# A change to a kernel

A Trainium2 kernel in raw Bass. Each change is traced through the code before it is run; then its result is given, and at the end why.

## The kernel

This version passes the check below. Parts that the changes do not touch are left out, as marked.

~~~python
from contextlib import ExitStack
import numpy as np
import concourse.bass as bass
from concourse import mybir
ALU = mybir.AluOpType
ACT = mybir.ActivationFunctionType
AX = mybir.AxisListType
F32 = mybir.dt.float32
F32R = mybir.dt.float32r
I32 = mybir.dt.int32
BF16 = mybir.dt.bfloat16
P = 128
B, S, D = 4, 512, 256
KD = D // P
TB = S // P
NT = B * TB
UP = 32
RSQRT_MAGIC = 0x5F3759DF
def as32(ap):
    return ap.bitcast(F32)
class Chain:
    def __init__(self, eng, sem):
        self.eng, self.sem, self.n, self.base = eng, sem, 0, 0
    def start(self, base):
        self.n, self.base = 0, base
    def step(self, ins):
        self.n += 1
        ins.then_inc(self.sem, 1)
        self.eng.wait_ge(self.sem, UP + self.base + self.n)
# ... lines 30 to 33 left out
    for _ in range(steps):
# ... lines 35 to 47 left out
class Scope:
    def __init__(self, nc, ctx, tag, sems):
        self.nc, self.ctx, self.tag, self.sems = nc, ctx, tag, sems
    def sb(self, name, shape, dt=F32):
        return self.ctx.enter_context(self.nc.sbuf_tensor(f"{self.tag}_{name}", shape, dt))
    def ps(self, name, shape, dt=F32):
        return self.ctx.enter_context(self.nc.psum_tensor(f"{self.tag}_{name}", shape, dt))
    def sem(self, name):
        return self.sems.of[f"{self.tag}_{name}"]
    def dma_sem(self, name):
        return self.ctx.enter_context(self.nc.semaphore(f"{self.tag}_{name}"))
# ... lines 59 to 65 left out
        last = nc.vector.bn_stats(st[:, i, :], x)
    ch.step(last)
    nc.vector.memset(tmp[:, 0:1], 0.0)
    for i, _ in enumerate(tiles):
        last = nc.vector.bn_aggr(mv[:, i, :], st[:, i, :])
# ... lines 71 to 93 left out
AG = 2 * AH
SA_SEMS = ("split_done", "dve_steps", "xn_ready", "xs_ready", "tp_full", "tp_free_act", "tp_free_dve", "qkv_full",
           "qkv_free", "stacked", "s_full", "max_ready", "exp_ready", "norm_ready", "av_done", "o_free", "y_full",
           "y_added", "v_ready", "later_split", "w_high")
def self_attention(nc, sems, X, ident, later, ctx_dram, w_kv, w_q, x_dram, ln_g, ln_b, q_g, k_g, wqT, wkT, wvT, woT, b_o):
    with ExitStack() as ctx:
        sc = Scope(nc, ctx, "sa", sems)
        w_hi = sc.sb("w_hi", [P, KD, 3 * D], F32R)
        w_lo = sc.sb("w_lo", [P, KD, 3 * D], F32R)
        wo = sc.sb("wo", [P, KD, D])
        g_in = sc.sb("g_in", [P, KD])
# ... lines 105 to 109 left out
        rstd = sc.sb("rstd", [P, NT])
        tmp = sc.sb("tmp", [P, TB * AG])
        xn = sc.sb("xn", [P, TB, D])
        xT = sc.sb("xT", [P, KD, S])
# ... lines 114 to 127 left out
        w_st = prob[:, 0:3, :].rearrange("p a n -> p (a n)").rearrange("p (k n) -> p k n", k=KD)
# ... lines 129 to 135 left out
        loaded, x0_loaded, x_loaded, later_loaded = sc.dma_sem("loaded"), sc.dma_sem("x0_loaded"), sc.dma_sem("x_loaded"), sc.dma_sem("later_loaded")
        later_split = sc.sem("later_split")
        w_high, split_done = sc.sem("w_high"), sc.sem("split_done")
        dve_steps = sc.sem("dve_steps")
        xn_ready, xs_ready = sc.sem("xn_ready"), sc.sem("xs_ready")
        tp_full, tp_free_act, tp_free_dve = sc.sem("tp_full"), sc.sem("tp_free_act"), sc.sem("tp_free_dve")
# ... lines 142 to 145 left out
        y_full, y_added, v_ready = sc.sem("y_full"), sc.sem("y_added"), sc.sem("v_ready")
        N_ST = 3 * AH
        UN = AH * TB
# ... lines 149 to 153 left out
        first = Fills([f for u in sorted(next_fills) for f in next_fills[u]])
        steady = Fills([f for u in range(UN + 3) for f in turns.get(u, []) + next_fills.get(u, [])])
        final = Fills([f for u in range(UN + 3) for f in turns.get(u, [])])
# ... lines 157 to 159 left out
        START = (first, 0, 0, 0)
        block = ctx.enter_context(nc.Block())
        @block.sync
        def _(sp):
# ... lines 164 to 176 left out
            for n in range(3):
                if n > 0:
                    sp.wait_ge(later_split, UP + 2 * n)
                if n < KD:
                    for j in range(2):
                        rows = w_kv[n * P:(n + 1) * P, j * XH * XD:(j + 1) * XH * XD]
# ... lines 183 to 202 left out
        def _(pe):
            def fill(c, f):
# ... lines 205 to 231 left out
            def qkv(i, b):
# ... lines 233 to 235 left out
                for out, c0, n in ((p_qk, 0, 2 * D), (p_v, 2 * D, D)):
                    steps = [(x, w, k) for x, w in ((xh, w_hi), (xh, w_lo), (xl, w_hi)) for k in range(KD)]
# ... lines 238 to 512 left out
XH, XD = 16, 64
# ... lines 514 to 518 left out
XA_SEMS = ("dve_steps", "normed", "ln_normed", "xs_ready", "ls_ready", "bg_full", "bg_act", "rot_ready",
# ... lines 520 to 524 left out
        sc = Scope(nc, ctx, "xw", sems)
# ... lines 526 to 530 left out
def cross_attention(nc, sems, X, ident, weights, ctx_dram, cos, sin, lat_g, lat_b, ctx_g, ctx_b, w_o, b_o):
    with ExitStack() as ctx:
        sc = Scope(nc, ctx, "xa", sems)
        wq, wkv_hi, wkv_lo, cx = weights.wq, weights.wkv_hi, weights.wkv_lo, weights.cx
        wo = sc.sb("wo", [P, XP, D])
        g_in = sc.sb("g_in", [P, 2, KD])
# ... lines 537 to 540 left out
        ones = sc.sb("ones", [P, XD])
        NL = max(CT + TB, NT)
        st = sc.sb("st", [P, NL, 6])
        mv = sc.sb("mv", [P, NL, 2])
        rstd = sc.sb("rstd", [P, NL])
        tmp = sc.sb("tmp", [P, NL])
# ... lines 547 to 559 left out
        spread = sc.sb("spread", [P, 2 * S // P])
# ... lines 561 to 605 left out
        def slot(b, k):
# ... lines 607 to 663 left out
        def _(pe):
            pe.wait_ge(m["pool_steps"], UP + 1)
            def product(out, x, w, halves):
                steps = [(x[i], w[j], k) for i, j in halves for k in range(KD)]
# ... lines 668 to 709 left out
            def scores(b, u):
# ... lines 711 to 714 left out
                for j in range(2):
                    rows = slice(j * XD, (j + 1) * XD)
# ... lines 717 to 853 left out
        def _(dve):
# ... lines 855 to 908 left out
                nc.vector.tensor_tensor(cT_lo[:, :, :], cT[:, :, :], as32(cT_hi[:, :, :]), ALU.subtract).then_inc(m["xs_ready"], 1)
# ... lines 910 to 916 left out
                nc.vector.tensor_tensor(x, p_sum[:, :].rearrange("p (a d) -> p a d", d=D), x, ALU.add).then_inc(m["y_added"], 1)
# ... lines 918 to 926 left out
            def chunk(b, u):
# ... lines 928 to 933 left out
                if c >= 1:
                    if c == 1:
                        dve.wait_ge(m["sum_full"], UP + g - 1)
                        first = ex[:, (u - 1) % 4, :, :]
                    else:
                        dve.wait_ge(m["added"], UP + g * (PC - 1) + c - 1)
                        first = acc[:, p % 2, :, :]
# ... lines 941 to 996 left out
            ch.step(nc.vector.reciprocal(rcp[:, :], p_sum[:, :]))
            divide(b, k)
            for h in range(TB // 2):
                dve.wait_ge(m["y_full"], UP + 2 * b + h + 1)
                t = b * TB + 2 * h
                x = X[:, t:t + 2, :]
                nc.vector.tensor_tensor(x, p_s[:, h, :, 0:D], x, ALU.add).then_inc(m["y_added"], 1)
# ... lines 1004 to 1007 left out
LAT = 128
LP = LH // 2
LG = LH // 4
MASKED = -1e30
KEPT = TB * (TB + 1) // 2 * P
FIRST = [i * (i + 1) // 2 * P for i in range(TB)]
# ... lines 1014 to 1024 stand in the diff
        w_lo = sc.sb("w_lo", [P, KD, D + LAT], F32R)
        u_hi = sc.sb("u_hi", [P, 2 * D], F32R)
        u_lo = sc.sb("u_lo", [P, 2 * D], F32R)
        wo = sc.sb("wo", [P, KD, D])
        g_in = sc.sb("g_in", [P, KD])
        st = sc.sb("st", [P, NT, 6])
        mv = sc.sb("mv", [P, NT, 2])
        rstd = sc.sb("rstd", [P, NT])
        tmp = sc.sb("tmp", [P, NT])
        xn = sc.sb("xn", [P, TB, D])
        xT = sc.sb("xT", [P, KD, S])
        xh = sc.sb("xh", [P, KD, S], F32R)
        xl = sc.sb("xl", [P, KD, S], F32R)
        cT = xT[:, 0, :]
        ch_ = sc.sb("ch", [P, S], F32R)
# ... lines 1040 to 1042 left out
        v_next = xn
# ... lines 1044 to 1049 left out
        nmx = sc.sb("nmx", [P, LH, TB])
        rc = sc.sb("rc", [P, TB, 4])
        prob = sc.sb("prob", [P, NB_P, KEPT])
        pT0 = sc.sb("pT0", [P, 4, 3, S])
        w_st = flat(pT0[:, 0, :, :])[:, 0:KD * (D + LAT)].rearrange("p (k n) -> p k n", k=KD)
        u_st = pT0[:, 1, 0, :]
        pT = [big[:, 0:4 * 3 * S].rearrange("p (h t n) -> p h t n", h=4, t=3), pT0[:, :, :, :]]
# ... lines 1057 to 1062 stand in the diff
        p_s = sc.ps("p_s", [P, NB_S, S])
        p_o = sc.ps("p_o", [P, S])
        m = {n: sc.sem(n) for n in LA_SEMS} | {n: sc.dma_sem(n) for n in LA_DMA_SEMS}
        BANKS = [[(3, 0)], [(2, P), (0, 0)], [(1, 0)]]
        PROJ = [("C", 0), ("Q", 0), ("Q", 1)] + [("KV", i) for i in range(TB)]
        NPJ = len(PROJ)
# ... lines 1069 to 1077 left out
        BANK = {more: {f: i % NB_S for i, f in enumerate(USERS[more])} for more in (False, True)}
        BANK["first"] = {f: i % NB_S for i, f in enumerate(PROJ)}
        assert len(USERS[True]) % NB_S == 0
        turned_rows = [("T", kk) for kk in range(KD)]
        turned_stacks = [("ST", a) for a in range(2 * LP)]
        NORM_AT = {LAG + 9: 0, LAG + 13: 1}
        def fills(more):
            items = []
            for s in range(LH + LAG):
# ... lines 1087 to 1090 left out
                if s in NORM_AT:
                    items += [("N", NORM_AT[s])]
            items += (turned_stacks[0:LP] if more else []) + [("N", 2), ("N", 3)] + (turned_stacks[LP:] if more else [])
            return Fills(items + [("O", 0), ("O", 1)], ("N",))
        first, steady, final = Fills(turned_rows + turned_stacks), fills(True), fills(False)
        def counts(b, more):
            p = steady if more else final
            return p, first.count + b * steady.count, first.act[-1] + b * steady.act[-1], first.dve[-1] + b * steady.dve[-1]
        START = (first, 0, 0, 0)
# ... lines 1100 to 1104 left out
        def _(sp):
            sp.dma_start(w_st[:, :, 0:D], w_q.rearrange("(k p) n -> p k n", p=P)).then_inc(m["loaded"], 16)
            sp.dma_start(w_st[:, :, D:D + LAT], w_dkv.rearrange("(k p) n -> p k n", p=P)).then_inc(m["loaded"], 16)
            sp.dma_start(u_st[:, 0:D], w_uk).then_inc(m["loaded"], 16)
            sp.dma_start(u_st[:, D:2 * D], w_uv).then_inc(m["loaded"], 16)
            with nc.allow_non_contiguous_dma("small vector"):
                sp.dma_start(g_in[:, :], g_dram.rearrange("(k p) -> p k", p=P)).then_inc(m["loaded"], 16)
# ... lines 1112 to 1119 stand in the diff
            nc.gpsimd.memset(v[:, :, :, LD + 1:32], 0.0).then_inc(m["pool_steps"], 1)
            nc.gpsimd.memset(as32(qT[:, :, :]), 0.0).then_inc(m["pool_steps"], 1)
            nc.gpsimd.memset(mask_b[:, :], 0.0).then_inc(m["pool_steps"], 1)
            nc.gpsimd.memset(ident_b[:, :], 0.0).then_inc(m["pool_steps"], 1)
            pool.wait_ge(m["pool_steps"], UP + 5)
            nc.gpsimd.affine_select(out=mask_b[:, :], in_=mask_b[:, :], compare_op=ALU.is_ge, fill=MASKED, base=0,
                                    pattern=[[-1, P]], channel_multiplier=1).then_inc(m["pool_steps"], 1)
            nc.gpsimd.affine_select(out=ident_b[:, :], in_=ident_b[:, :], compare_op=ALU.not_equal, fill=1.0, base=0,
                                    pattern=[[-1, P]], channel_multiplier=1).then_inc(m["pool_steps"], 1)
        @block.tensor
        def _(pe):
            def fill(c, f):
                plan, _, act0, dve0 = c
                n = plan.no[f]
                pe.wait_ge(m["tp_free_act"], UP + act0 + plan.act[max(n - 1, 0)])
                pe.wait_ge(m["tp_free_dve"], UP + dve0 + plan.dve[max(n - 1, 0)])
                return p_tp[:, n % 2, :]
            def emptied(c, f):
                plan, _, act0, dve0 = c
                n = plan.no[f]
                pe.wait_ge(m["tp_free_act"], UP + act0 + plan.act[n + 1])
                pe.wait_ge(m["tp_free_dve"], UP + dve0 + plan.dve[n + 1])
            def turn_rows(c, f, b):
                if f[1] == 0:
                    pe.wait_ge(m["xn_ready"], UP + b + 1)
                bank = fill(c, f)
                for i in range(TB):
                    last = nc.tensor.transpose(bank[:, i * P:(i + 1) * P], xn[:, i, f[1] * P:(f[1] + 1) * P], ident[:, :])
                last.then_inc(m["tp_full"], 1)
            def turn_stack(c, f, b):
# ... lines 1150 to 1155 left out
                last.then_inc(m["tp_full"], 1)
            def project(f, b, bank):
                out = p_s[:, bank, :]
                steps = [(x, w, kk) for x, w in ((xh, w_hi), (xh, w_lo), (xl, w_hi)) for kk in range(KD)]
                if f[0] == "C":
                    pe.wait_ge(m["xs_ready"], UP + b + 1)
# ... lines 1162 to 1176 left out
            def turn_sums(c, g, b):
# ... lines 1178 to 1181 left out
                last.then_inc(m["tp_full"], 1)
            def turn_normed(c, k, b):
                emptied(c, ("N", LG - 1))
                bank = fill(c, ("O", k))
                rows = on[:, :, :, :, :].rearrange("p i g a d -> p i (g a d)")
# ... lines 1187 to 1189 left out
            def attention(b, more):
                c = counts(b, more)
                users = USERS[more]
                def take(f):
                    n = users.index(f)
                    if n >= NB_S:
                        before = users[n - NB_S]
# ... lines 1197 to 1285 left out
        def _(act):
# ... lines 1287 to 1297 left out
            def rows_out(c, b):
                plan, fills0, _, _ = c
                act.wait_ge(m["tp_full"], UP + fills0 + plan.no[("T", 0)] + 1)
                nc.scalar.activation(xT[:, 0, :], p_tp[:, 0, :], ACT.Identity, scale=g_in[:, 0:1]).then_inc(m["tp_free_act"], 1)
# ... lines 1302 to 1376 left out
        def _(dve):
# ... lines 1378 to 1384 left out
            def rows(b):
# ... lines 1386 to 1389 left out
            def rows_out(c):
                plan, fills0, _, _ = c
                dve.wait_ge(m["tp_full"], UP + fills0 + plan.no[("T", 1)] + 1)
                nc.vector.tensor_scalar(xT[:, 1, :], p_tp[:, 1, :], g_in[:, 1:2], None, ALU.mult).then_inc(m["tp_free_dve"], 1)
# ... lines 1394 to 1399 left out
                nc.vector.tensor_tensor(xl[:, :, :], xT[:, :, :], as32(xh[:, :, :]), ALU.subtract).then_inc(m["xs_ready"], 1)
# ... lines 1401 to 1426 left out
            def attention(b, more):
# ... lines 1428 to 1441 left out
                        nc.vector.tensor_copy(pT[h // 4 % 2][:, h % 4, n, c0:S], p_tp[:, plan.bank(("P", h, n)), c0:S]).then_inc(m["tp_free_dve"], 1)
# ... lines 1443 to 1452 left out
                                last = nc.vector.tensor_reduce(nmx[:, s, i:i + 1], p_s[:, BANK[more][("S", s, n)], c0:c0 + nk], AX.X, ALU.max,
                                                               negate=True)
# ... lines 1455 to 1479 left out
                dve.wait_ge(m["y_full"], UP + b + 1)
                dve.wait_ge(m["x2_stored"], 16)
                for i in range(TB):
                    x = flat(tile_of(X, b * TB + i))
                    last = nc.vector.tensor_tensor(x, p_s[:, i // 2, (i % 2) * D:(i % 2 + 1) * D], x, ALU.add)
                last.then_inc(m["y_added"], 1)
                dve.wait_ge(m["y_added"], UP + b + 1)
            ch.start(0)
            rms(0, TB)
            before = ch.n
            rows(0)
            dve.wait_ge(m["loaded"], W_LOADS)
            rows_out(START)
            split_rows(START)
            dve.wait_ge(m["w_high"], UP + 1)
            nc.vector.tensor_tensor(w_lo[:, :, :], w_st, as32(w_hi[:, :, :]), ALU.subtract).then_inc(m["w_split"], 1)
# ... lines 1496 to 1499 left out
            dve.wait_ge(m["pool_steps"], UP + 7)
            stack(0, slice(0, 2))
            for f in turned_stacks:
                stack_out(START, f)
            first_steps, loop_steps = ch.n, ch.n - before - start_extra + LG
            with dve.Fori(0, B - 1) as b:
                ch.start(first_steps + b * loop_steps)
                attention(b, True)
                assert ch.n == loop_steps, (ch.n, loop_steps)
            ch.start(first_steps + (B - 1) * loop_steps)
            attention(B - 1, False)
# ... lines 1511 to 1558 stand in the diff
            with nc.allow_non_contiguous_dma("small vectors"):
# ... lines 1560 to 1601 stand in the diff
            for nb in range(NB):
# ... lines 1603 to 1669 stand in the diff
            xs = [X[:, t, :] for t in range(NT)]
            row_stats(nc, ch, xs, st, mv, tmp)
# ... lines 1672 to 1690 stand in the diff
            for t in range(NT):
                last = nc.vector.max_index(ix[:, t, :], mx[:, t, :], lg[:, t, :])
# ... lines 1693 to 1754 stand in the diff
            last.then_inc(m["final"], 1)
def program(nc, x, w, out, until=9):
    with ExitStack() as ctx:
        X = ctx.enter_context(nc.sbuf_tensor("X", [P, NT, D], F32))
        ident = ctx.enter_context(nc.sbuf_tensor("ident", [P, P], F32))
        id_ready = ctx.enter_context(nc.semaphore("id_ready"))
        stored = ctx.enter_context(nc.semaphore("stored"))
        sems = Semaphores(nc, ctx, [f"{tag}_{n}" for tag, names in (("sa", SA_SEMS), ("xa", XA_SEMS), ("la", LA_SEMS), ("me", ME_SEMS))
                                    for n in names])
        with nc.Block() as block:
            @block.sync
            def _(sp):
                sems.raise_all(sp)
            @block.gpsimd
            def _(pool):
                nc.gpsimd.memset(ident[:, :], 0.0).then_inc(id_ready, 1)
                pool.wait_ge(id_ready, 1)
                nc.gpsimd.affine_select(out=ident[:, :], in_=ident[:, :], compare_op=ALU.not_equal, fill=1.0, base=0,
                                        pattern=[[-1, P]], channel_multiplier=1).then_inc(id_ready, 1)
        shared = ctx.enter_context(ExitStack())
        weights = CrossWeights(nc, shared, sems)
        self_attention(nc, sems, X, ident, weights, w["ctx_1024"], w["L0_xattn_Wkv"], w["L0_xattn_Wq"], x, w["L0_attn_ln_gamma"], w["L0_attn_ln_beta"], w["L0_attn_q_gamma"], w["L0_attn_k_gamma"],
                       w["L0_attn_w_q"], w["L0_attn_w_k"], w["L0_attn_w_v"], w["L0_attn_w_o"], w["L0_attn_b_o"])
        if until >= 2:
            cross_attention(nc, sems, X, ident, weights, w["ctx_1024"], w["L0_xattn_cos"], w["L0_xattn_sin"], w["L0_xattn_ln_lat_g"], w["L0_xattn_ln_lat_b"],
                            w["L0_xattn_ln_ctx_g"], w["L0_xattn_ln_ctx_b"], w["L0_xattn_Wo"],
                            w["L0_xattn_bo"])
# ... lines 1782 to 1791 stand in the diff
            def _(sp):
                sp.dma_start(out.rearrange("b (i p) d -> p (b i) d", p=P), X[:, 0:NT, :]).then_inc(stored, 16)
                sp.wait_ge(stored, 16)
_TRANSPOSED = ("L0_attn_w_q", "L0_attn_w_k", "L0_attn_w_v", "L0_attn_w_o")
def kernel(**inputs):
    import numpy as _np
# ... lines 1798 to 1802 left out
    for name, a in inputs.items():
        a = _np.asarray(a)
        a = _np.ascontiguousarray(a.T if name in _TRANSPOSED else a)
        arrays[f"in_{name}"] = a
        aps[name] = nc.dram_tensor(f"in_{name}", a.shape, _mybir.dt.from_np(a.dtype), kind="ExternalInput").ap()
    out = nc.dram_tensor("out_x", (B, S, D), _mybir.dt.float32, kind="ExternalOutput").ap()
# ... lines 1809 to 1811 left out
~~~

## The check

Each version is built for the chip and then run in the instruction-level simulator with its race detector on. The run must end, and the outputs must be finite and agree with the reference within bounds. A version can fail by a data race, a semaphore race, a deadlock, NaN or inf, wrong values, a read of memory that it has not written, or a refusal by the build. The simulator fills memory that was never written with NaN and refuses most reads of bytes that still belong to an earlier tile.

## Change 1, to the kernel above

~~~diff
--- before.py
+++ after.py
@@ -1014,11 +1014,11 @@
 NB_P = 4
 LAG = 2
 NB_S = 5
-LA_SEMS = ("w_high", "w_split", "u_split", "dve_steps", "pool_steps", "xn_ready", "xs_ready", "tp_full", "tp_free_act", "tp_free_dve",
+LA_SEMS = ("blank_ready", "w_high", "w_split", "u_split", "dve_steps", "pool_steps", "xn_ready", "xs_ready", "tp_full", "tp_free_act", "tp_free_dve",
            "cs_ready", "proj_full", "proj_out", "v_ready", "stacked", "s_full", "max_ready", "exp_ready",
            "av_done", "o_free", "y_full", "y_added")
-LA_DMA_SEMS = ("loaded", "x2_stored")
-def latent_attention(nc, sems, X, ident, x2_dram, g_dram, w_q, w_dkv, w_uk, w_uv, w_o):
+LA_DMA_SEMS = ("loaded", "x2_stored", "rows_blank")
+def latent_attention(nc, sems, X, ident, x2_dram, rows_dram, g_dram, w_q, w_dkv, w_uk, w_uv, w_o):
     with ExitStack() as ctx:
         sc = Scope(nc, ctx, "la", sems)
         w_hi = sc.sb("w_hi", [P, KD, D + LAT], F32R)
@@ -1057,6 +1057,7 @@
         oT = sc.sb("oT", [P, LG, S])
         on = sc.sb("on", [P, TB, LG, 4, LD])
         onT = sc.sb("onT", [P, KD, S])
+        blank = sc.sb("blank", [P, ROW])
         ident_b = sc.sb("ident_b", [P, P], BF16)
         mask_b = sc.sb("mask_b", [P, P], BF16)
         p_tp = sc.ps("p_tp", [P, 2, S])
@@ -1112,8 +1113,13 @@
             sp.dma_start(x2_dram, X[:, :, :]).then_inc(m["x2_stored"], 16)
             sp.wait_ge(m["loaded"], W_LOADS)
             sp.dma_start(wo[:, :, :], w_o.rearrange("(k p) n -> p k n", p=P)).then_inc(m["loaded"], 16)
+            sp.wait_ge(m["blank_ready"], UP + 1)
+            for i in range(SLOT_TILES):
+                sp.dma_start(rows_dram[i * P:(i + 1) * P, :], blank[:, :]).then_inc(m["rows_blank"], 16)
+            sp.wait_ge(m["rows_blank"], 16 * SLOT_TILES)
         @block.gpsimd
         def _(pool):
+            nc.gpsimd.memset(blank[:, :], 0.0).then_inc(m["blank_ready"], 1)
             pool.wait_ge(m["w_high"], UP + 1)
             nc.gpsimd.tensor_tensor(u_lo[:, :], u_st, as32(u_hi[:, :]), ALU.subtract).then_inc(m["u_split"], 1)
             nc.gpsimd.memset(v[:, :, :, LD:LD + 1], 1.0).then_inc(m["pool_steps"], 1)
@@ -1511,48 +1517,64 @@
 NE, EH = 8, 512
 EC = EH // P
 NB = NT // TB
-ME_SEMS = ("dve_steps", "iota_ready", "xn_ready", "tp_full", "tp_free", "ts_ready", "lg_full", "diff_ready",
-           "ediff_ready", "comb_ready", "x2_added", "combT_full", "combT_ready", "w_split", "h_full", "silu_ready", "h_ready",
-           "y_full", "y_added", "final")
-ME_DMA_SEMS = ("loaded", "comb_stored", "stored", "x2_loaded", "w_loaded")
-def experts(nc, sems, X, ident, x2_dram, g_dram, gate_w, w1, w2, comb_dram, out):
+SLOT_TILES = 2 * NT + NE - 1
+ROW = D + 2
+NX = 6
+ME_SEMS = ("dve_steps", "iota_ready", "masks_ready", "xn_ready", "tp_full", "tp_free", "lg_full", "diff_ready",
+           "ediff_ready", "scaled", "copied", "chosen", "ranked", "slots_ready", "tiles_ready", "x2_added", "x_turned", "t_ready", "h_full", "silu_ready",
+           "h_turned", "hT_ready", "y_full", "y_ready", "dest_ready", "final")
+ME_DMA_SEMS = ("loaded", "stored", "x2_loaded", "w_loaded", "scattered", "rows_loaded", "y_scattered", "y_loaded")
+def experts(nc, sems, X, ident, x2_dram, rows_dram, g_dram, gate_w, w1, w2, out):
     with ExitStack() as ctx:
         sc = Scope(nc, ctx, "me", sems)
-        T = NT * P
+        N = SLOT_TILES
         g_in = sc.sb("g_in", [P, KD])
         gate = sc.sb("gate", [P, KD, NE])
         st = sc.sb("st", [P, NT, 6])
         mv = sc.sb("mv", [P, NT, 2])
         rstd = sc.sb("rstd", [P, NT])
         tmp = sc.sb("tmp", [P, NT])
-        t_hi = sc.sb("t_hi", [P, KD, T], F32R)
-        t_lo = sc.sb("t_lo", [P, KD, T], F32R)
         lg = sc.sb("lg", [P, NT, NE])
         mx = sc.sb("mx", [P, NT, NE])
         ix = sc.sb("ix", [P, NT, NE], mybir.dt.uint32)
         top = sc.sb("top", [P, NT, 2])
         gt = sc.sb("gt", [P, 3, NT])
         num = sc.sb("num", [P, NE])
+        starts = sc.sb("starts", [P, N])
+        before = sc.sb("before", [P, P])
+        ones = sc.sb("ones", [P, P])
+        lower = sc.sb("lower", [P, NE, NE])
         oh = sc.sb("oh", [P, 2, NT, NE])
-        comb = sc.sb("comb", [P, NT, NE])
-        combT = sc.sb("combT", [P, P])
-        w_st = sc.sb("w_st", [P, 2, KD * EH])
-        w_hi = sc.sb("w_hi", [P, 2, 2, KD * EH], F32R)
-        w_lo = sc.sb("w_lo", [P, 2, 2, KD * EH], F32R)
-        cb = sc.sb("cb", [P, 2, T])
-        sg = sc.sb("sg", [P, 2, S])
-        h_hi = sc.sb("h_hi", [P, 2, EC, S], F32R)
-        h_lo = sc.sb("h_lo", [P, 2, EC, S], F32R)
-        xn = cb[:, :, :].rearrange("p a (t d) -> p (a t) d", d=D)
-        tT0 = sc.sb("tT0", [P, KD, S])
-        tT = [tT0, sg]
+        chosen = sc.sb("chosen", [P, NT, NE])
+        place = sc.sb("place", [P, NT, NE])
+        size = sc.sb("size", [P, NE])
+        size_i = sc.sb("size_i", [P, NE], I32)
+        first = sc.sb("first", [P, NE])
+        spread = sc.sb("spread", [P, NE, NE])
+        slot = sc.sb("slot", [P, 2, NT])
+        slot_i = sc.sb("slot_i", [P, 2, NT], I32)
+        reached = sc.sb("reached", [P, N, NE])
+        expert = sc.sb("expert", [P, N])
+        expert_i = sc.sb("expert_i", [P, N], I32)
+        xe = sc.sb("xe", [P, 2, NT, ROW])
+        tT = sc.sb("tT", [P, 2, KD, S])
+        w1s = sc.sb("w1s", [P, NE, KD, EH])
+        w2s = sc.sb("w2s", [P, NE, EC, D])
+        xt = sc.sb("xt", [P, NX, ROW])
+        dest = sc.sb("dest", [P, 4, 1], I32)
+        xT = sc.sb("xT", [P, 2, KD, P])
+        h = sc.sb("h", [P, 2, EH])
+        hT = sc.sb("hT", [P, 2, EH])
+        y = sc.sb("y", [P, 4, D])
         x2 = sc.sb("x2", [P, NT, D])
-        p_h = sc.ps("p_h", [P, 4, S])
-        p_y = sc.ps("p_y", [P, 2, 2, S])
+        y_in = [w1s[:, 0:4, :, :].rearrange("p e k n -> p (e k n)").rearrange("p (t d) -> p t d", d=D),
+                w1s[:, 4:8, :, :].rearrange("p e k n -> p (e k n)").rearrange("p (t d) -> p t d", d=D)]
+        y_dram = nc.dram_tensor("routed", [1 + 2 * NT * P, D], F32).ap()
+        p_t = sc.ps("p_t", [P, 2, S])
+        p_h = sc.ps("p_h", [P, 2, S])
+        p_ht = sc.ps("p_ht", [P, 2, S])
+        p_y = sc.ps("p_y", [P, 2, S])
         m = {n: sc.sem(n) for n in ME_SEMS} | {n: sc.dma_sem(n) for n in ME_DMA_SEMS}
-        w_loaded = m["w_loaded"]
-        cb_loaded = [sc.dma_sem(f"cb_loaded{i}") for i in range(2)]
-        NC = NB * EC
         block = ctx.enter_context(nc.Block())
         @block.sync
         def _(sp):
@@ -1560,42 +1582,64 @@
                 sp.dma_start(g_in[:, :], g_dram.rearrange("(k p) -> p k", p=P)).then_inc(m["loaded"], 16)
                 sp.dma_start(gate[:, :, :], gate_w.rearrange("(k p) n -> p k n", p=P)).then_inc(m["loaded"], 16)
             sp.dma_start(x2[:, :, :], x2_dram).then_inc(m["x2_loaded"], 16)
-            sp.wait_ge(m["combT_ready"], UP + 1)
-            sp.dma_start(comb_dram.rearrange("e (t n) -> t e n", n=P), combT[:, :]).then_inc(m["comb_stored"], 16)
-            sp.wait_ge(m["comb_stored"], 16)
-            with sp.Fori(0, NE // 2) as ep:
-                for j in range(2):
-                    sp.wait_ge(m["h_ready"], UP + ep * 2 * NC - (1 - j) * NC)
-                    sp.dma_start(cb[:, j, :], comb_dram[bass.ds(2 * ep + j, 1), :].broadcast_to([P, T])).then_inc(cb_loaded[j], 16)
+            for e in range(NE):
+                sp.dma_start(w1s[:, e, :, :], w1[e].rearrange("(k p) n -> p k n", p=P)).then_inc(m["w_loaded"], 16)
+                sp.dma_start(w2s[:, e, :, :], w2[e].rearrange("(k p) n -> p k n", p=P)).then_inc(m["w_loaded"], 16)
+            sp.wait_ge(m["scattered"], 16 * 2 * NT)
+            for i in range(N):
+                if i >= NX:
+                    sp.wait_ge(m["x_turned"], UP + i - NX + 1)
+                    sp.wait_ge(m["dest_ready"], UP + i - NX + 1)
+                    sp.wait_ge(m["y_ready"], UP + i - NX + 1)
+                sp.dma_start(xt[:, i % NX, :], rows_dram[i * P:(i + 1) * P, :]).then_inc(m["rows_loaded"], 16)
+            sp.wait_ge(m["h_full"], UP + N)
+            sp.wait_ge(m["y_scattered"], 16 * N)
+            for j in range(2):
+                sp.dma_start(y_in[j], y_dram[1 + j * NT * P:1 + (j + 1) * NT * P, :].rearrange("(t p) d -> p t d", p=P)).then_inc(m["y_loaded"], 16)
             sp.wait_ge(m["final"], UP + 1)
             sp.dma_start(out.rearrange("b (i p) d -> p (b i) d", p=P), X[:, 0:NT, :]).then_inc(m["stored"], 16)
             sp.wait_ge(m["stored"], 16)
         @block.gpsimd
         def _(pool):
             nc.gpsimd.iota(num[:, :], [[1, NE]], base=0, channel_multiplier=0, allow_small_or_imprecise_dtypes=True).then_inc(m["iota_ready"], 1)
-            with pool.Fori(0, NE) as e:
-                pool.wait_ge(m["w_split"], UP + e)
-                pool.dma_start(w_st[:, 0, :].rearrange("p (k n) -> p k n", k=KD),
-                               w1[bass.ds(e, 1), :, :].rearrange("e (k p) n -> p (e k) n", p=P)).then_inc(w_loaded, 16)
-                pool.dma_start(w_st[:, 1, :].rearrange("p (k n) -> p k n", k=EC),
-                               w2[bass.ds(e, 1), :, :].rearrange("e (k p) n -> p (e k) n", p=P)).then_inc(w_loaded, 16)
+            nc.gpsimd.iota(starts[:, :], [[P, N]], base=0, channel_multiplier=0, allow_small_or_imprecise_dtypes=True).then_inc(m["iota_ready"], 1)
+            for j in range(2):
+                nc.gpsimd.iota(xe[:, j, :, D], [[P, NT]], base=1 + j * NT * P, channel_multiplier=1, allow_small_or_imprecise_dtypes=True)\
+                    .then_inc(m["iota_ready"], 1)
+            nc.gpsimd.memset(ones[:, :], 1.0).then_inc(m["masks_ready"], 1)
+            nc.gpsimd.memset(before[:, :], 1.0).then_inc(m["masks_ready"], 1)
+            pool.wait_ge(m["masks_ready"], UP + 2)
+            nc.gpsimd.affine_select(out=before[:, :], in_=before[:, :], compare_op=ALU.is_ge, fill=0.0, base=-1,
+                                    pattern=[[1, P]], channel_multiplier=-1).then_inc(m["masks_ready"], 1)
+            pool.wait_ge(m["iota_ready"], UP + 4)
+            pool.wait_ge(m["slots_ready"], UP + 1)
+            pool.wait_ge(m["copied"], UP + NT)
+            for t in range(NT):
+                for j in range(2):
+                    pool.indirect_dma_start(rows_dram[:, :], bass.IndirectOffsetOnAxis(ap=slot_i[:, j, t:t + 1], axis=0),
+                                            xe[:, j, t, :], None).then_inc(m["scattered"], 16)
+            for i in range(N):
+                pool.wait_ge(m["y_ready"], UP + i + 1)
+                pool.wait_ge(m["dest_ready"], UP + i + 1)
+                pool.indirect_dma_start(y_dram[:, :], bass.IndirectOffsetOnAxis(ap=dest[:, i % 4, :], axis=0),
+                                        y[:, i % 4, :], None).then_inc(m["y_scattered"], 16)
         @block.tensor
         def _(pe):
             pe.wait_ge(m["loaded"], 32)
             def turn(nb):
                 pe.wait_ge(m["xn_ready"], UP + nb + 1)
                 for k in range(KD):
-                    if nb > 1:
-                        pe.wait_ge(m["tp_free"], UP + KD * (nb - 2) + k + 1)
+                    if nb > 0:
+                        pe.wait_ge(m["tp_free"], UP + KD * (nb - 1) + k + 1)
                     for i in range(TB):
-                        last = nc.tensor.transpose(p_y[:, nb % 2, k, i * P:(i + 1) * P], xn[:, nb * TB + i, k * P:(k + 1) * P], ident[:, :])
+                        last = nc.tensor.transpose(p_t[:, k, i * P:(i + 1) * P], xe[:, 0, nb * TB + i, k * P:(k + 1) * P], ident[:, :])
                     last.then_inc(m["tp_full"], 1)
             def logits(nb):
                 pe.wait_ge(m["tp_free"], UP + KD * (nb + 1))
                 for i in range(TB):
                     t = nb * TB + i
                     for k in range(KD):
-                        last = nc.tensor.matmul(p_h[:, 2, t * NE:(t + 1) * NE], tT[nb % 2][:, k, i * P:(i + 1) * P], gate[:, k, :],
+                        last = nc.tensor.matmul(p_h[:, 0, t * NE:(t + 1) * NE], tT[:, nb % 2, k, i * P:(i + 1) * P], gate[:, k, :],
                                                 start=(k == 0), stop=(k == KD - 1))
                 last.then_inc(m["lg_full"], 1)
             turn(0)
@@ -1603,67 +1647,104 @@
                 if nb + 1 < NB:
                     turn(nb + 1)
                 logits(nb)
-            pe.wait_ge(m["comb_ready"], UP + 1)
-            nc.tensor.transpose(p_h[:, 3, 0:P], comb[:, :, :].rearrange("p t e -> p (t e)"), ident[:, :]).then_inc(m["combT_full"], 1)
-            pe.wait_ge(m["combT_ready"], UP + 1)
-            pe.wait_ge(m["ts_ready"], UP + NB)
-            def weights(j):
-                return [w[:, j, 0, :].rearrange("p (k n) -> p k n", k=KD) for w in (w_hi, w_lo)], \
-                       [w[:, j, 1, :].rearrange("p (k n) -> p k n", k=EC) for w in (w_hi, w_lo)]
-            def hidden(ep, j, nb, c):
-                (w1h, w1l), _ = weights(j)
-                r = nb * EC + c
-                pe.wait_ge(m["silu_ready"], UP + ep * 2 * NC + j * NC + r - 3)
-                steps = [(w, x, k) for w, x in ((w1h, t_hi), (w1l, t_hi), (w1h, t_lo)) for k in range(KD)]
-                for n, (w, x, k) in enumerate(steps):
-                    last = nc.tensor.matmul(p_h[:, r % 4, :], w[:, k, c * P:(c + 1) * P], x[:, k, nb * S:(nb + 1) * S],
-                                            start=(n == 0), stop=(n == len(steps) - 1))
+            pe.wait_ge(m["masks_ready"], UP + 3)
+            pe.wait_ge(m["chosen"], UP + 1)
+            rows = chosen[:, :, :].rearrange("p t e -> p (t e)")
+            nc.tensor.matmul(p_y[:, 0, 0:NT * NE], before[:, :], rows, start=True, stop=False)
+            for d in range(1, NT):
+                nc.tensor.matmul(p_y[:, 0, d * NE:NT * NE], ones[:, :], rows[:, 0:(NT - d) * NE], start=False, stop=(d == NT - 1))
+            for t in range(NT):
+                last = nc.tensor.matmul(p_y[:, 1, 0:NE], ones[:, :], rows[:, t * NE:(t + 1) * NE], start=(t == 0), stop=(t == NT - 1))
+            last.then_inc(m["ranked"], 1)
+            def turn_rows(i):
+                pe.wait_ge(m["rows_loaded"], 16 * (i + 1))
+                if i >= 2:
+                    pe.wait_ge(m["t_ready"], UP + i - 1)
+                for k in range(KD):
+                    last = nc.tensor.transpose(p_t[:, i % 2, k * P:(k + 1) * P], xt[:, i % NX, k * P:(k + 1) * P], ident[:, :])
+                last.then_inc(m["x_turned"], 1)
+            def hidden(i):
+                e = pe.value_load(expert_i[0:1, i:i + 1], min_val=0, max_val=NE - 1)
+                pe.wait_ge(m["t_ready"], UP + i + 1)
+                if i >= 2:
+                    pe.wait_ge(m["silu_ready"], UP + i - 1)
+                for k in range(KD):
+                    last = nc.tensor.matmul(p_h[:, i % 2, :], xT[:, i % 2, k, :], w1s[:, bass.ds(e, 1), k, :].rearrange("p e n -> p (e n)"),
+                                            start=(k == 0), stop=(k == KD - 1))
                 last.then_inc(m["h_full"], 1)
-            def back(ep, j, nb):
-                _, (w2h, w2l) = weights(j)
-                blocks = ep * 2 * NB + j * NB + nb
-                pe.wait_ge(m["h_ready"], UP + blocks * EC + EC)
-                pe.wait_ge(m["y_added"], UP + blocks - 1)
-                for i in range(TB):
-                    steps = [(x, w, c) for c in range(EC) for x, w in ((h_hi, w2h), (h_hi, w2l), (h_lo, w2h))]
-                    for n, (x, w, c) in enumerate(steps):
-                        last = nc.tensor.matmul(p_y[:, nb % 2, i // 2, (i % 2) * D:(i % 2 + 1) * D], x[:, nb % 2, c, i * P:(i + 1) * P],
-                                                w[:, c, :], start=(n == 0), stop=(n == len(steps) - 1))
+                return e
+            def turn_hidden(i):
+                pe.wait_ge(m["silu_ready"], UP + i + 1)
+                if i >= 2:
+                    pe.wait_ge(m["hT_ready"], UP + i - 1)
+                for c in range(EC):
+                    last = nc.tensor.transpose(p_ht[:, i % 2, c * P:(c + 1) * P], h[:, i % 2, c * P:(c + 1) * P], ident[:, :])
+                last.then_inc(m["h_turned"], 1)
+            def back(i, e):
+                pe.wait_ge(m["hT_ready"], UP + i + 1)
+                if i >= 2:
+                    pe.wait_ge(m["y_ready"], UP + i - 1)
+                for c in range(EC):
+                    last = nc.tensor.matmul(p_y[:, i % 2, 0:D], hT[:, i % 2, c * P:(c + 1) * P], w2s[:, bass.ds(e, 1), c, :].rearrange("p e n -> p (e n)"),
+                                            start=(c == 0), stop=(c == EC - 1))
                 last.then_inc(m["y_full"], 1)
-            def pair(ep, first):
-                for n in range(2 * NB):
-                    j, nb = divmod(n, NB)
-                    if nb == 0:
-                        pe.wait_ge(m["w_split"], UP + 2 * ep + j + 1)
-                    for c in range(EC):
-                        hidden(ep, j, nb, c)
-                    if n > 0:
-                        back(ep, *divmod(n - 1, NB))
-                    elif not first:
-                        back(ep - 1, 1, NB - 1)
-            pair(0, True)
-            with pe.Fori(1, NE // 2) as ep:
-                pair(ep, False)
-            back(NE // 2 - 1, 1, NB - 1)
+            pe.wait_ge(m["tiles_ready"], UP + 1)
+            pe.wait_ge(m["w_loaded"], 16 * 2 * NE)
+            turn_rows(0)
+            e = [hidden(0)]
+            turn_rows(1)
+            for i in range(N):
+                if i + 1 < N:
+                    e.append(hidden(i + 1))
+                turn_hidden(i)
+                if i > 0:
+                    back(i - 1, e[i - 1])
+                if i + 2 < N:
+                    turn_rows(i + 2)
+            back(N - 1, e[N - 1])
         @block.scalar
         def _(act):
             act.wait_ge(m["loaded"], 32)
+            act.wait_ge(m["scaled"], UP + 1)
             for nb in range(NB):
                 if nb > 1:
                     act.wait_ge(m["lg_full"], UP + nb - 1)
-                    act.wait_ge(m["ts_ready"], UP + nb - 1)
                 for k in range(KD):
                     act.wait_ge(m["tp_full"], UP + KD * nb + k + 1)
-                    nc.scalar.activation(tT[nb % 2][:, k, :], p_y[:, nb % 2, k, :], ACT.Identity, scale=g_in[:, k:k + 1]).then_inc(m["tp_free"], 1)
+                    nc.scalar.activation(tT[:, nb % 2, k, :], p_t[:, k, :], ACT.Identity, scale=g_in[:, k:k + 1]).then_inc(m["tp_free"], 1)
+            for t in range(NT):
+                nc.scalar.activation(xe[:, 1, t, 0:D], X[:, t, :], ACT.Copy, scale=rstd[:, t:t + 1]).then_inc(m["copied"], 1)
             act.wait_ge(m["diff_ready"], UP + 1)
             nc.scalar.activation(gt[:, 2, :], gt[:, 1, :], ACT.Exp).then_inc(m["ediff_ready"], 1)
-            act.wait_ge(m["combT_full"], UP + 1)
-            nc.scalar.activation(combT[:, :], p_h[:, 3, 0:P], ACT.Copy).then_inc(m["combT_ready"], 1)
-            with act.Fori(0, NE // 2) as ep:
-                for r in range(2 * NC):
-                    act.wait_ge(m["h_full"], UP + ep * 2 * NC + r + 1)
-                    act.wait_ge(m["h_ready"], UP + ep * 2 * NC + r - 1)
-                    nc.scalar.activation(sg[:, r % 2, :], p_h[:, r % 4, :], ACT.Silu).then_inc(m["silu_ready"], 1)
+            def rows_out(i):
+                act.wait_ge(m["x_turned"], UP + i + 1)
+                if i >= 2:
+                    act.wait_ge(m["h_full"], UP + i - 1)
+                for k in range(KD):
+                    last = nc.scalar.activation(xT[:, i % 2, k, :], p_t[:, i % 2, k * P:(k + 1) * P], ACT.Identity, scale=g_in[:, k:k + 1])
+                last.then_inc(m["t_ready"], 1)
+            def hidden_out(i):
+                act.wait_ge(m["h_full"], UP + i + 1)
+                if i >= 2:
+                    act.wait_ge(m["h_turned"], UP + i - 1)
+                nc.scalar.activation(h[:, i % 2, :], p_h[:, i % 2, :], ACT.Silu).then_inc(m["silu_ready"], 1)
+            def back_out(i):
+                act.wait_ge(m["y_full"], UP + i + 1)
+                act.wait_ge(m["dest_ready"], UP + i + 1)
+                if i >= 4:
+                    act.wait_ge(m["y_scattered"], 16 * (i - 3))
+                nc.scalar.activation(y[:, i % 4, :], p_y[:, i % 2, 0:D], ACT.Copy, scale=xt[:, i % NX, D + 1:D + 2]).then_inc(m["y_ready"], 1)
+            rows_out(0)
+            hidden_out(0)
+            rows_out(1)
+            for i in range(N):
+                if i + 1 < N:
+                    hidden_out(i + 1)
+                if i > 0:
+                    back_out(i - 1)
+                if i + 2 < N:
+                    rows_out(i + 2)
+            back_out(N - 1)
         @block.vector
         def _(dve):
             ch = Chain(dve, m["dve_steps"])
@@ -1672,19 +1753,19 @@
             ch.step(nc.vector.tensor_tensor(tmp[:, :], mv[:, :, 0], mv[:, :, 0], ALU.mult))
             ch.step(nc.vector.scalar_tensor_tensor(mv[:, :, 1], mv[:, :, 1], 1e-6, tmp[:, :], ALU.add, ALU.add))
             newton_rsqrt(nc, ch, rstd[:, :], mv[:, :, 1], tmp[:, :], None)
+            nc.vector.memset(tmp[:, 0:1], 0.0).then_inc(m["scaled"], 1)
             for t in range(NT):
-                last = nc.vector.tensor_scalar(xn[:, t, :], xs[t], rstd[:, t:t + 1], None, ALU.mult)
+                last = nc.vector.tensor_scalar(xe[:, 0, t, 0:D], xs[t], rstd[:, t:t + 1], None, ALU.mult)
                 if t % TB == TB - 1:
                     last.then_inc(m["xn_ready"], 1)
-            for nb in range(NB):
-                dve.wait_ge(m["tp_free"], UP + KD * (nb + 1))
-                c = slice(nb * S, (nb + 1) * S)
-                ch.step(nc.vector.tensor_copy(t_hi[:, :, c], tT[nb % 2][:, :, :]))
-                nc.vector.tensor_tensor(t_lo[:, :, c], tT[nb % 2][:, :, :], as32(t_hi[:, :, c]), ALU.subtract).then_inc(m["ts_ready"], 1)
             dve.wait_ge(m["x2_loaded"], 16)
-            dve.wait_ge(m["iota_ready"], UP + 1)
+            dve.wait_ge(m["copied"], UP + NT)
+            nc.vector.tensor_tensor(X[:, :, :], X[:, :, :], x2[:, :, :], ALU.add).then_inc(m["x2_added"], 1)
+            dve.wait_ge(m["iota_ready"], UP + 4)
+            nc.vector.tensor_tensor(lower[:, :, :], num[:, :].unsqueeze(2).broadcast_to([P, NE, NE]),
+                                    num[:, :].unsqueeze(1).broadcast_to([P, NE, NE]), ALU.is_gt)
             dve.wait_ge(m["lg_full"], UP + NB)
-            ch.step(nc.vector.tensor_copy(lg[:, :, :], p_h[:, 2, 0:NT * NE].rearrange("p (t e) -> p t e", e=NE)))
+            ch.step(nc.vector.tensor_copy(lg[:, :, :], p_h[:, 0, 0:NT * NE].rearrange("p (t e) -> p t e", e=NE)))
             for t in range(NT):
                 last = nc.vector.max(mx[:, t, :], lg[:, t, :])
             ch.step(last)
@@ -1693,62 +1774,52 @@
             nc.vector.tensor_tensor(gt[:, 1, :], mx[:, :, 1], mx[:, :, 0], ALU.subtract).then_inc(m["diff_ready"], 1)
             ch.step(nc.vector.memset(tmp[:, :], 0.0))
             ch.step(nc.vector.tensor_copy(top[:, :, :], ix[:, :, 0:2]))
-            dve.wait_ge(m["ediff_ready"], UP + 1)
-            ch.step(nc.vector.tensor_scalar_add(tmp[:, :], gt[:, 2, :], 1.0))
-            ch.step(nc.vector.reciprocal(gt[:, 0, :], tmp[:, :]))
-            nc.vector.tensor_tensor(gt[:, 1, :], gt[:, 2, :], gt[:, 0, :], ALU.mult)
             for j in range(2):
                 last = nc.vector.tensor_tensor(oh[:, j, :, :], num[:, :].unsqueeze(1).broadcast_to([P, NT, NE]),
                                                top[:, :, j:j + 1].broadcast_to([P, NT, NE]), ALU.is_equal)
             ch.step(last)
+            nc.vector.tensor_tensor(chosen[:, :, :], oh[:, 0, :, :], oh[:, 1, :, :], ALU.add).then_inc(m["chosen"], 1)
+            dve.wait_ge(m["ediff_ready"], UP + 1)
+            ch.step(nc.vector.tensor_scalar_add(tmp[:, :], gt[:, 2, :], 1.0))
+            ch.step(nc.vector.reciprocal(gt[:, 0, :], tmp[:, :]))
+            nc.vector.tensor_copy(xe[:, 0, :, D + 1], gt[:, 0, :])
+            nc.vector.tensor_tensor(xe[:, 1, :, D + 1], gt[:, 2, :], gt[:, 0, :], ALU.mult)
+            dve.wait_ge(m["ranked"], UP + 1)
+            ch.step(nc.vector.tensor_scalar(size_i[:, :], p_y[:, 1, 0:NE], float(P - 1), None, ALU.add))
+            ch.step(nc.vector.tensor_scalar(size_i[:, :], size_i[:, :], P.bit_length() - 1, None, ALU.arith_shift_right))
+            ch.step(nc.vector.tensor_scalar(size[:, :], size_i[:, :], 1.0, float(P), ALU.max, ALU.mult))
+            ch.step(nc.vector.tensor_tensor(spread[:, :, :], lower[:, :, :], size[:, :].unsqueeze(1).broadcast_to([P, NE, NE]), ALU.mult))
+            ch.step(nc.vector.tensor_reduce(first[:, :], spread[:, :, :], AX.X, ALU.add))
+            ch.step(nc.vector.tensor_tensor(place[:, :, :], p_y[:, 0, 0:NT * NE].rearrange("p (t e) -> p t e", e=NE),
+                                            first[:, :].unsqueeze(1).broadcast_to([P, NT, NE]), ALU.add))
             for j in range(2):
-                last = nc.vector.tensor_tensor(oh[:, j, :, :], oh[:, j, :, :], gt[:, j, :].unsqueeze(2).broadcast_to([P, NT, NE]), ALU.mult)
+                last = nc.vector.tensor_tensor(oh[:, j, :, :], oh[:, j, :, :], place[:, :, :], ALU.mult)
             ch.step(last)
-            nc.vector.tensor_tensor(comb[:, :, :], oh[:, 0, :, :], oh[:, 1, :, :], ALU.add).then_inc(m["comb_ready"], 1)
-            def split_weights(e, ep, j):
-                dve.wait_ge(w_loaded, 32 * (e + 1))
-                dve.wait_ge(m["y_full"], UP + ep * 2 * NB - (1 - j) * NB)
-                ch.step(nc.vector.tensor_copy(w_hi[:, j, :, :], w_st[:, :, :]))
-                nc.vector.tensor_tensor(w_lo[:, j, :, :], w_st[:, :, :], as32(w_hi[:, j, :, :]), ALU.subtract).then_inc(m["w_split"], 1)
-            def add(ep, j, nb):
-                dve.wait_ge(m["y_full"], UP + ep * 2 * NB + j * NB + nb + 1)
-                xb = X[:, nb * TB:(nb + 1) * TB, :]
-                nc.vector.tensor_tensor(xb, p_y[:, nb % 2, :, :].rearrange("p a (c d) -> p (a c) d", d=D), xb, ALU.add).then_inc(m["y_added"], 1)
-            def pair(ep, first, more):
-                for j in range(2):
-                    dve.wait_ge(cb_loaded[j], 16 * ep + 16)
-                    for nb in range(NB):
-                        for c in range(EC):
-                            r = j * NC + nb * EC + c
-                            dve.wait_ge(m["silu_ready"], UP + ep * 2 * NC + r + 1)
-                            s = sg[:, r % 2, :]
-                            ch.step(nc.vector.tensor_tensor(s, s, cb[:, j, nb * S:(nb + 1) * S], ALU.mult))
-                            dve.wait_ge(m["y_full"], UP + ep * 2 * NB + j * NB + nb - 1)
-                            ch.step(nc.vector.tensor_copy(h_hi[:, nb % 2, c, :], s))
-                            nc.vector.tensor_tensor(h_lo[:, nb % 2, c, :], s, as32(h_hi[:, nb % 2, c, :]), ALU.subtract).then_inc(m["h_ready"], 1)
-                            dve.wait_ge(m["h_ready"], UP + ep * 2 * NC + r + 1)
-                        if nb > 0:
-                            add(ep, j, nb - 1)
-                        elif j > 0:
-                            add(ep, j - 1, NB - 1)
-                        elif not first:
-                            add(ep - 1, 1, NB - 1)
-                        if nb == 1 and (j == 0 or more):
-                            split_weights(2 * ep + j + 1, ep + j, 1 - j)
-            split_weights(0, 0, 0)
-            nc.vector.tensor_tensor(X[:, :, :], X[:, :, :], x2[:, :, :], ALU.add).then_inc(m["x2_added"], 1)
+            ch.step(nc.vector.tensor_reduce(slot[:, :, :], oh[:, :, :, :], AX.X, ALU.add))
+            nc.vector.tensor_copy(slot_i[:, :, :], slot[:, :, :]).then_inc(m["slots_ready"], 1)
+            ch.step(nc.vector.tensor_tensor(reached[:, :, :], starts[:, :].unsqueeze(2).broadcast_to([P, N, NE]),
+                                            first[:, :].unsqueeze(1).broadcast_to([P, N, NE]), ALU.is_ge))
+            ch.step(nc.vector.tensor_reduce(expert[:, :], reached[:, :, :], AX.X, ALU.add))
+            nc.vector.tensor_scalar(expert_i[:, :], expert[:, :], 1.0, None, ALU.subtract).then_inc(m["tiles_ready"], 1)
+            def routes(i):
+                dve.wait_ge(m["rows_loaded"], 16 * (i + 1))
+                if i >= 4:
+                    dve.wait_ge(m["y_scattered"], 16 * (i - 3))
+                    dve.wait_ge(m["y_ready"], UP + i - 3)
+                nc.vector.tensor_copy(dest[:, i % 4, :], xt[:, i % NX, D:D + 1]).then_inc(m["dest_ready"], 1)
+            def hidden_turned(i):
+                dve.wait_ge(m["h_turned"], UP + i + 1)
+                if i >= 2:
+                    dve.wait_ge(m["y_full"], UP + i - 1)
+                nc.vector.tensor_copy(hT[:, i % 2, :], p_ht[:, i % 2, :]).then_inc(m["hT_ready"], 1)
+            for i in range(N):
+                routes(i)
+                hidden_turned(i)
+            dve.wait_ge(m["y_loaded"], 16)
             dve.wait_ge(m["x2_added"], UP + 1)
-            START = ch.n
-            pair(0, True, True)
-            STEPS = ch.n - START
-            with dve.Fori(1, NE // 2 - 1) as ep:
-                ch.start(START + ep * STEPS)
-                pair(ep, False, True)
-                assert ch.n == STEPS, (ch.n, STEPS)
-            ch.start(START + (NE // 2 - 1) * STEPS)
-            pair(NE // 2 - 1, False, False)
-            add(NE // 2 - 1, 1, NB - 1)
-            dve.wait_ge(m["y_added"], UP + NE * NB)
+            ch.step(nc.vector.tensor_tensor(X[:, :, :], X[:, :, :], y_in[0], ALU.add))
+            dve.wait_ge(m["y_loaded"], 32)
+            ch.step(nc.vector.tensor_tensor(X[:, :, :], X[:, :, :], y_in[1], ALU.add))
             layer_norm_stats(nc, ch, xs, st, mv, rstd, tmp, 1e-5)
             for t in range(NT):
                 last = nc.vector.tensor_scalar(xs[t], xs[t], mv[:, t, 0:1], rstd[:, t:t + 1], ALU.subtract, ALU.mult)
@@ -1782,10 +1853,10 @@
         shared.close()
         if until >= 3:
             x2_dram = nc.dram_tensor("x2", [P, NT, D], F32).ap()
-            latent_attention(nc, sems, X, ident, x2_dram, w["L0_ffn_g1"], w["L0_ffn_Wq"], w["L0_ffn_Wdkv"], w["L0_ffn_Wuk"], w["L0_ffn_Wuv"], w["L0_ffn_Wo"])
+            rows_dram = nc.dram_tensor("rows", [SLOT_TILES * P, ROW], F32).ap()
+            latent_attention(nc, sems, X, ident, x2_dram, rows_dram, w["L0_ffn_g1"], w["L0_ffn_Wq"], w["L0_ffn_Wdkv"], w["L0_ffn_Wuk"], w["L0_ffn_Wuv"], w["L0_ffn_Wo"])
         if until >= 4:
-            comb_dram = nc.dram_tensor("comb", [NE, NT * P], F32).ap()
-            experts(nc, sems, X, ident, x2_dram, w["L0_ffn_g2"], w["L0_ffn_gate_w"], w["L0_ffn_w1"], w["L0_ffn_w2"], comb_dram, out)
+            experts(nc, sems, X, ident, x2_dram, rows_dram, w["L0_ffn_g2"], w["L0_ffn_gate_w"], w["L0_ffn_w1"], w["L0_ffn_w2"], out)
             return
         with nc.Block() as block:
             @block.sync
~~~

### Trace

1. The diff, in order.
 - LA: semaphore `blank_ready`, DMA semaphore `rows_blank`, tile `blank` [128, 258], and 39 DMAs of zeros into `rows_dram`; Pool gets a memset in front.
 - ME constants and lists: `SLOT_TILES = 39`, `ROW = 258`, `NX = 6`; new semaphores; `comb`, `t_hi/t_lo`, `h_hi/h_lo` and `cb` go, with their waits.
 - ME memory: `xe`, resident `w1s`/`w2s`, ring `xt` (6), `dest` and `y` (4), `xT`, `h`, `hT` (2), `y_in` over `w1s`, DRAM `routed`; PSUM `p_t`, `p_h`, `p_ht`, `p_y`, two banks each.
 - Sync: weight loads, 39 row loads on `rows_loaded`, two loads on `y_loaded`.
 - Pool: iotas, masks, 32 scatters on `scattered`, 39 scatters on `y_scattered`.
 - PE, ACT, DVE: rank matmuls, slot arithmetic, a pipeline over 39 tiles.
 - Program: `rows_dram` replaces `comb_dram`.

2. Space. `xe` 33024, `w1s` 32768, `w2s` 32768, `x2` 16384, `X` 16384, `tT` 8192, `xt` 6192, `h`+`hT`+`y` 12288, `xT` 2048, `reached` 1248 bytes; the rest is a few KiB. The sum is near 165 KiB, well under 208. PSUM is 4 × 2 = 8 banks, exactly full. `y_in[j]` spans 4·2·512 = 4096 floats = 16·256, which fits.

3. Blank rows. `blank` is memset before `blank_ready` reaches UP+1; all 39·128 rows are written, and sync waits 16·39, the full total. Later scatters therefore land on written rows. Padding rows hold destination 0 and gate 0, and row 0 of `routed` is never read back.

4. Ranks and slots. `before[p, f]` is 1 where f − p − 1 ≥ 0, so the matmul counts earlier tokens in a tile. The matmuls d = 1..15 add tile t−d to tile t under one `start=True` over the whole 128 columns, so `has_written` is set for every column added to. `size` becomes max(ceil(n/128), 1)·128; at most 32 + 7 = 39 tiles are needed. `first[e]` sums sizes of lower experts through `lower`. `expert_i` is the count of reached starts minus 1, in 0..7. The values come out right.

5. Early hand-offs. ACT reads `rstd` after `scaled`; DVE updates `X` after `copied` reaches UP+16. `p_t[k]` is refilled after `tp_free` of block nb−1. `tT[nb % 2]` waits `lg_full` UP+nb−1. `p_h` bank 0 holds logits until DVE copies them; PE then waits `tiles_ready`. Column D comes from Pool iotas with a wait for all four; column D+1 from DVE before `slots_ready`, with several completed `ch.step`s between. Closed.

6. Does the pipeline hang? PE: turn 0, hidden 0, turn 1, then i=0: hidden 1 (`t_ready` 2), turn_hidden 0 (`silu_ready` 1), turn 2 (`t_ready` 1). ACT runs rows_out 0, hidden_out 0, rows_out 1, hidden_out 1, rows_out 2 (`h_full` 1), hidden_out 2, back_out 0. DVE at i=4 waits `y_scattered` 16 and `y_ready` 1, both made by tile 0 alone. Sync at i=6 waits `x_turned`, `dest_ready` and `y_ready` at 1. At i=38, back_out 38 waits `y_scattered` 560, tile 34's. Every wait looks backwards, so there is no cycle.

7. Slot reuse. `xT[i%2]` waits `h_full` i−1, `h[i%2]` `h_turned` i−1, `hT[i%2]` `y_full` i−1, `p_y[i%2]` `y_ready` i−1, `p_ht[i%2]` `hT_ready` i−1. All counts are made by one in-order engine each and name tile i−2. `y_in` overwrites `w1s` after `h_full` UP+39. These close.

8. Are the DMA counts as sound? Sync issues `xt` loads 0..5 with nothing between them, all `.then_inc(m["rows_loaded"], 16)`. PE's turn_rows(0) waits `16 * (i + 1)` = 16 while up to 96 can arrive. The Trainium skill's DMA page says a DMA posts its 16 as separate engine completions, that completion is not FIFO per issuing engine, and that with two DMAs in flight on one semaphore such a wait can pass before the earlier one has landed. Load 1's early increments can fill up load 0's count. PE then transposes `xt[:, 0, :]` too early, and DVE's routes(0) reads column D likewise. In a middle trip, i=20, load 20 is issued once tile 14 is finished, so loads 15..20 may overlap, and the wait for 16·16 has the same flaw. For the last tile the wait is 16·39, the full total, and is sound.

9. Is there another line that orders these loads? The conditions for i ≥ 6 limit the ring only to six in flight. None makes load i+1 wait for load i. The neighbouring unchanged code does so: sync waits `loaded` at `W_LOADS` before issuing `wo` on that semaphore, and the removed code used a separate `cb_loaded[j]` per slot.

10. The same form elsewhere: `y_loaded` has two loads issued together and DVE waits 16 for `y_in[0]`. `y_scattered` gets scatter i while i−1..i−3 can be in flight, and ACT and DVE wait 16·(i−3) before overwriting `y` and `dest`. `scattered` is awaited only at its total 512, which is sound.

11. Could a data race come first? The 32 scatters into `rows_dram` hit distinct rows. The `routed` scatters may overlap on row 0 from several padding tiles, and nothing orders these writes; whether that counts depends on how indirect destinations are compared, and padding falls at each expert's tail. It is possible and comes after the first `rows_loaded` wait.

12. Weighing: arithmetic, space and liveness hold. The earliest fault is the intermediate wait on `rows_loaded`, which increments of different loads can meet, at the very first tile and on every input. The unordered data reads follow from it, and row 0 is second. The forecast is a semaphore race.

Verdict before the run: it fails with a semaphore race (chance of passing: 20 in 100).

### Result

The version failed with a semaphore race.

~~~text
SemaphoreRace: DVE (I-18438) waits for semaphore $213 me_rows_loaded >= 16, which can be met by SP (I-15027) (incremented it to 16) and also by SP (I-15032) (incremented it to 96): on hardware the wait may pass after either.
~~~

## Why change 1 failed

Another version passed the same check. Against the failing version (the hunks that bear on the fault; 3 others are left out):

~~~diff
--- before.py
+++ after.py
@@ -1523,7 +1523,7 @@
 ME_SEMS = ("dve_steps", "iota_ready", "masks_ready", "xn_ready", "tp_full", "tp_free", "lg_full", "diff_ready",
            "ediff_ready", "scaled", "copied", "chosen", "ranked", "slots_ready", "tiles_ready", "x2_added", "x_turned", "t_ready", "h_full", "silu_ready",
            "h_turned", "hT_ready", "y_full", "y_ready", "dest_ready", "final")
-ME_DMA_SEMS = ("loaded", "stored", "x2_loaded", "w_loaded", "scattered", "rows_loaded", "y_scattered", "y_loaded")
+ME_DMA_SEMS = ("loaded", "stored", "x2_loaded", "w_loaded", "scattered")
 def experts(nc, sems, X, ident, x2_dram, rows_dram, g_dram, gate_w, w1, w2, out):
     with ExitStack() as ctx:
         sc = Scope(nc, ctx, "me", sems)
@@ -1569,12 +1570,15 @@
         x2 = sc.sb("x2", [P, NT, D])
         y_in = [w1s[:, 0:4, :, :].rearrange("p e k n -> p (e k n)").rearrange("p (t d) -> p t d", d=D),
                 w1s[:, 4:8, :, :].rearrange("p e k n -> p (e k n)").rearrange("p (t d) -> p t d", d=D)]
-        y_dram = nc.dram_tensor("routed", [1 + 2 * NT * P, D], F32).ap()
+        y_dram = nc.dram_tensor("routed", [N * P + 2 * NT * P, D], F32).ap()
         p_t = sc.ps("p_t", [P, 2, S])
         p_h = sc.ps("p_h", [P, 2, S])
         p_ht = sc.ps("p_ht", [P, 2, S])
         p_y = sc.ps("p_y", [P, 2, S])
         m = {n: sc.sem(n) for n in ME_SEMS} | {n: sc.dma_sem(n) for n in ME_DMA_SEMS}
+        rows_loaded = [sc.dma_sem(f"rows_loaded{i}") for i in range(NX)]
+        y_scattered = [sc.dma_sem(f"y_scattered{i}") for i in range(4)]
+        y_loaded = [sc.dma_sem(f"y_loaded{i}") for i in range(2)]
         block = ctx.enter_context(nc.Block())
         @block.sync
         def _(sp):
@@ -1591,11 +1595,12 @@
                     sp.wait_ge(m["x_turned"], UP + i - NX + 1)
                     sp.wait_ge(m["dest_ready"], UP + i - NX + 1)
                     sp.wait_ge(m["y_ready"], UP + i - NX + 1)
-                sp.dma_start(xt[:, i % NX, :], rows_dram[i * P:(i + 1) * P, :]).then_inc(m["rows_loaded"], 16)
+                sp.dma_start(xt[:, i % NX, :], rows_dram[i * P:(i + 1) * P, :]).then_inc(rows_loaded[i % NX], 16)
             sp.wait_ge(m["h_full"], UP + N)
-            sp.wait_ge(m["y_scattered"], 16 * N)
+            for i in range(4):
+                sp.wait_ge(y_scattered[i], 16 * len(range(i, N, 4)))
             for j in range(2):
-                sp.dma_start(y_in[j], y_dram[1 + j * NT * P:1 + (j + 1) * NT * P, :].rearrange("(t p) d -> p t d", p=P)).then_inc(m["y_loaded"], 16)
+                sp.dma_start(y_in[j], y_dram[(N + j * NT) * P:(N + (j + 1) * NT) * P, :].rearrange("(t p) d -> p t d", p=P)).then_inc(y_loaded[j], 16)
             sp.wait_ge(m["final"], UP + 1)
             sp.dma_start(out.rearrange("b (i p) d -> p (b i) d", p=P), X[:, 0:NT, :]).then_inc(m["stored"], 16)
             sp.wait_ge(m["stored"], 16)
@@ -1622,7 +1628,7 @@
                 pool.wait_ge(m["y_ready"], UP + i + 1)
                 pool.wait_ge(m["dest_ready"], UP + i + 1)
                 pool.indirect_dma_start(y_dram[:, :], bass.IndirectOffsetOnAxis(ap=dest[:, i % 4, :], axis=0),
-                                        y[:, i % 4, :], None).then_inc(m["y_scattered"], 16)
+                                        y[:, i % 4, :], None).then_inc(y_scattered[i % 4], 16)
         @block.tensor
         def _(pe):
             pe.wait_ge(m["loaded"], 32)
@@ -1657,7 +1663,7 @@
                 last = nc.tensor.matmul(p_y[:, 1, 0:NE], ones[:, :], rows[:, t * NE:(t + 1) * NE], start=(t == 0), stop=(t == NT - 1))
             last.then_inc(m["ranked"], 1)
             def turn_rows(i):
-                pe.wait_ge(m["rows_loaded"], 16 * (i + 1))
+                pe.wait_ge(rows_loaded[i % NX], 16 * (i // NX + 1))
                 if i >= 2:
                     pe.wait_ge(m["t_ready"], UP + i - 1)
                 for k in range(KD):
@@ -1732,7 +1738,7 @@
                 act.wait_ge(m["y_full"], UP + i + 1)
                 act.wait_ge(m["dest_ready"], UP + i + 1)
                 if i >= 4:
-                    act.wait_ge(m["y_scattered"], 16 * (i - 3))
+                    act.wait_ge(y_scattered[i % 4], 16 * (i // 4))
                 nc.scalar.activation(y[:, i % 4, :], p_y[:, i % 2, 0:D], ACT.Copy, scale=xt[:, i % NX, D + 1:D + 2]).then_inc(m["y_ready"], 1)
             rows_out(0)
             hidden_out(0)
@@ -1802,11 +1808,11 @@
             ch.step(nc.vector.tensor_reduce(expert[:, :], reached[:, :, :], AX.X, ALU.add))
             nc.vector.tensor_scalar(expert_i[:, :], expert[:, :], 1.0, None, ALU.subtract).then_inc(m["tiles_ready"], 1)
             def routes(i):
-                dve.wait_ge(m["rows_loaded"], 16 * (i + 1))
+                dve.wait_ge(rows_loaded[i % NX], 16 * (i // NX + 1))
                 if i >= 4:
-                    dve.wait_ge(m["y_scattered"], 16 * (i - 3))
+                    dve.wait_ge(y_scattered[i % 4], 16 * (i // 4))
                     dve.wait_ge(m["y_ready"], UP + i - 3)
-                nc.vector.tensor_copy(dest[:, i % 4, :], xt[:, i % NX, D:D + 1]).then_inc(m["dest_ready"], 1)
+                nc.vector.tensor_tensor(dest[:, i % 4, :], xt[:, i % NX, D:D + 1], spare[:, i:i + 1], ALU.max).then_inc(m["dest_ready"], 1)
             def hidden_turned(i):
                 dve.wait_ge(m["h_turned"], UP + i + 1)
                 if i >= 2:
@@ -1815,10 +1821,10 @@
             for i in range(N):
                 routes(i)
                 hidden_turned(i)
-            dve.wait_ge(m["y_loaded"], 16)
+            dve.wait_ge(y_loaded[0], 16)
             dve.wait_ge(m["x2_added"], UP + 1)
             ch.step(nc.vector.tensor_tensor(X[:, :, :], X[:, :, :], y_in[0], ALU.add))
-            dve.wait_ge(m["y_loaded"], 32)
+            dve.wait_ge(y_loaded[1], 16)
             ch.step(nc.vector.tensor_tensor(X[:, :, :], X[:, :, :], y_in[1], ALU.add))
             layer_norm_stats(nc, ch, xs, st, mv, rstd, tmp, 1e-5)
             for t in range(NT):
~~~

Sync issues row loads 0 to 5 with no wait between them, each with `.then_inc(m["rows_loaded"], 16)`; its waits begin at `if i >= NX`. In `routes(0)`, DVE waits for `16 * (i + 1)` = 16. The message names one SP increment that brings the count to 16 and another that brings it to 96 = 6 · 16, likely loads 0 and 5. Either can meet the wait, so it does not identify load 0.

The DMA page gives the rule: a DMA's 16 increments come from separate engine completions, DMAs need not complete in issue order, and each in-flight slot needs its own semaphore.

The repair uses `rows_loaded[i % NX]` with the threshold `16 * (i // NX + 1)`. Load i+6 shares load i's semaphore, but is issued only after `x_turned` and `dest_ready` reach UP+i+1. PE and DVE have then both passed their waits for load i. This is a cure.

`y_scattered[i % 4]` and `y_loaded[j]` do the same for the sister counts.

A chip could be harmed: the page reports stale partitions on trn2 from this pattern, so PE could transpose, and DVE could take destinations from, rows not yet landed. This kernel's failure on a chip is not run.

The trace in hindsight. The forecast was right. Step 8 decided it: its 16 against "up to 96" are the two counts of the message, and it names DVE's `routes(0)`, the wait reported. Step 9 takes `W_LOADS` by name, since its value stands in left-out lines. The result confirms `rows_loaded` only. The `y_loaded` and `y_scattered` doubts of step 10 were not reported, but the passing version splits both. Step 11's row 0 was milder in wording than the arithmetic: 39 · 128 = 4992 slots less 4096 routed rows leave 896 padding rows on every input. The result leaves open whether the checker would object. The passing version seems to avoid that overlap: the `ALU.max` with `spare[:, i:i + 1]` and the larger `routed` tensor, read back from row `N * P` on, suggest that padding gets its own rows below `N * P`. The lines that fill `spare` are not printed, so this is inferred.

To carry over. When a change prefetches through a ring of DMA buffers, list the DMAs that can be in flight on each semaphore at every intermediate wait. Several there with a threshold below their full total identify no single transfer; check for one semaphore per slot, reused only after its waiters have passed or after the increments they count have arrived.
